# A change to a kernel

A Trainium2 kernel in Tile. Each change is traced through the code before it is run; then its result is given, and at the end why.

## The inputs

From the reference program:

~~~python
kernel_name = 'mk_gps_d4_gnn_r32_3acf6d'
~~~

The reference program's inputs, by name, type and shape:

~~~text
x: float32 [3125, 256]
src: int32 [50000]
dst: int32 [50000]
edge_weight: float32 [50000]
node_vec: float32 [3125]
L0_gnn_weight: float32 [256, 256]
L0_gnn_bias: float32 [256]
L0_mix_Wq: float32 [256, 256]
L0_mix_bq: float32 [256]
L0_mix_Wk: float32 [256, 256]
L0_mix_bk: float32 [256]
L0_mix_Wv: float32 [256, 256]
L0_mix_bv: float32 [256]
L0_mix_Wo: float32 [256, 256]
L0_mix_bo: float32 [256]
L0_mix_W1: float32 [256, 1024]
L0_mix_b1: float32 [1024]
L0_mix_W2: float32 [1024, 256]
L0_mix_b2: float32 [256]
L0_mix_ln1_g: float32 [256]
L0_mix_ln1_b: float32 [256]
L0_mix_ln2_g: float32 [256]
L0_mix_ln2_b: float32 [256]
L0_ffn_Wr: float32 [256, 8]
L0_ffn_br: float32 [8]
L0_ffn_W1: float32 [8, 256, 256]
L0_ffn_b1: float32 [8, 256]
L0_ffn_g1: float32 [8, 256]
L0_ffn_be1: float32 [8, 256]
L0_ffn_m1: float32 [8, 256]
L0_ffn_v1: float32 [8, 256]
L0_ffn_W2: float32 [8, 256, 256]
L0_ffn_b2: float32 [8, 256]
L0_ffn_g2: float32 [8, 256]
L0_ffn_be2: float32 [8, 256]
L0_ffn_m2: float32 [8, 256]
L0_ffn_v2: float32 [8, 256]
L0_ffn_Wo: float32 [8, 256, 256]
L0_ffn_bo: float32 [8, 256]
L1_gnn_W1: float32 [512, 256]
L1_gnn_a_src1: float32 [1, 4, 128]
L1_gnn_a_dst1: float32 [1, 4, 128]
L1_gnn_b1: float32 [512]
L1_gnn_W2: float32 [256, 512]
L1_gnn_a_src2: float32 [1, 1, 256]
L1_gnn_a_dst2: float32 [1, 1, 256]
L1_gnn_b2: float32 [256]
L1_mix_kln_weight: float32 [8, 1, 32]
L1_mix_kln_bias: float32 [8, 1, 32]
L1_mix_vln_weight: float32 [8, 1, 32]
L1_mix_vln_bias: float32 [8, 1, 32]
L1_ffn_Wr: float32 [256, 8]
L1_ffn_W1s: float32 [256, 1024]
L1_ffn_b1s: float32 [1024]
L1_ffn_W2s: float32 [1024, 256]
L1_ffn_b2s: float32 [256]
L1_ffn_W1p: float32 [8, 256, 1024]
L1_ffn_b1p: float32 [8, 1024]
L1_ffn_W2p: float32 [8, 1024, 256]
L1_ffn_b2p: float32 [8, 256]
L2_gnn_W1: float32 [256, 256]
L2_gnn_a_src1: float32 [4, 64]
L2_gnn_a_dst1: float32 [4, 64]
L2_gnn_b1: float32 [256]
L2_gnn_W2: float32 [256, 256]
L2_gnn_a_src2: float32 [1, 256]
L2_gnn_a_dst2: float32 [1, 256]
L2_gnn_b2: float32 [256]
L2_mix_t: float32 [4]
L2_mix_w_qkv: float32 [256, 384]
L2_mix_mem_kv: float32 [2, 4, 32, 4]
L2_mix_w_out: float32 [128, 256]
L2_mix_b_out: float32 [256]
L2_mix_g_out: float32 [256]
L2_mix_g_pre: float32 [256]
L2_ffn_attention_mask: float32 [8, 1, 1, 128]
L2_ffn_wr: float32 [256, 1]
L2_ffn_br: float32 [1]
L2_ffn_w1: float32 [256, 1024]
L2_ffn_b1: float32 [1024]
L2_ffn_w2: float32 [1024, 256]
L2_ffn_b2: float32 [256]
L3_gnn_gat_w: float32 [256, 256]
L3_gnn_gat_a_src: float32 [4, 64]
L3_gnn_gat_a_tgt: float32 [4, 64]
L3_gnn_gat_b: float32 [256]
L3_gnn_ln_local_g: float32 [256]
L3_gnn_ln_local_b: float32 [256]
L3_gnn_ln_global_g: float32 [256]
L3_gnn_ln_global_b: float32 [256]
L3_gnn_ln2_g: float32 [256]
L3_gnn_ln2_b: float32 [256]
L3_gnn_in_proj_w: float32 [512, 256]
L3_gnn_conv_w: float32 [256, 4]
L3_gnn_conv_b: float32 [256]
L3_gnn_x_proj_w: float32 [48, 256]
L3_gnn_dt_proj_w: float32 [256, 16]
L3_gnn_dt_proj_b: float32 [256]
L3_gnn_A_log: float32 [256, 16]
L3_gnn_D_param: float32 [256]
L3_gnn_out_proj_w: float32 [256, 256]
L3_gnn_wl: float32 [256, 256]
L3_gnn_wg: float32 [256, 256]
L3_gnn_ff1_w: float32 [512, 256]
L3_gnn_ff1_b: float32 [512]
L3_gnn_ff2_w: float32 [256, 512]
L3_gnn_ff2_b: float32 [256]
L3_mix_Wq: float32 [256, 256]
L3_mix_Wk: float32 [256, 256]
L3_mix_Wv: float32 [256, 256]
L3_mix_Wm: float32 [256, 256]
L3_mix_W1: float32 [512, 512]
L3_mix_W2: float32 [512, 256]
L3_mix_g1: float32 [256]
L3_mix_b1: float32 [256]
L3_mix_g2: float32 [256]
L3_mix_b2: float32 [256]
L3_ffn_gate_w: float32 [256, 8]
L3_ffn_gate_b: float32 [8]
L3_ffn_w1: float32 [8, 256, 1024]
L3_ffn_b1: float32 [8, 1024]
L3_ffn_w2: float32 [8, 1024, 256]
L3_ffn_b2: float32 [8, 256]
~~~

## The kernel

This version passes the check below. Parts that the changes do not touch are left out, as marked.

~~~python
from contextlib import ExitStack
from itertools import chain
import numpy as np
import concourse.bacc as bacc
import concourse.bass as bass
import concourse.tile as tile
from concourse import mybir
from concourse.bass_utils import run_bass_kernel_spmd
from concourse.masks import make_identity
F32 = mybir.dt.float32
BF16 = mybir.dt.bfloat16
I32 = mybir.dt.int32
AF = mybir.ActivationFunctionType
ALU = mybir.AluOpType
AX = mybir.AxisListType
PSUM = bass.MemoryType.PSUM
DRAM = bass.MemoryType.DRAM
N = 3125
D = 256
E = 50000
P = 125
NT = N // P
KC = D // 128
NG = 5
GB = NT // NG
GW = GB * P
EC = E // P
# ... lines 28 to 32 left out
SLOT = 128
# ... lines 34 to 47 left out
BLK = 2 * P
MAXB = (2 * N + 8 * (BLK - 1)) // BLK
OFTEN = 29
CAP = 489
GROUPS = [(g, min(4, NT - g)) for g in range(0, NT, 4)]
# ... lines 53 to 67 left out
class Net:
    def __init__(self, tc, ins):
        self.tc, self.nc, self.ins = tc, tc.nc, ins
# ... lines 71 to 76 stand in the diff
    def evac(self, out, in_):
        self.flip ^= 1
        if self.flip:
            self.nc.vector.tensor_copy(out, in_)
        else:
            self.nc.scalar.copy(out, in_)
    def weight(self, pool, name, tag=None, view=None):
        ap = self.ins[name] if view is None else view
        k, m = ap.shape
        t = pool.tile([128, k // 128, m], F32, name=tag or name)
        self.nc.sync.dma_start(t, ap.rearrange("(c p) m -> p c m", p=128))
        return t
    def rows(self, pool, name, parts=P, tag=None, view=None):
        ap = self.ins[name] if view is None else view
        m = ap.shape[-1]
        wide = 1 if parts == 1 else 128
        t = pool.tile([wide, m], F32, name=tag or name)
        self.nc.sync.dma_start(t, bass.AP(tensor=ap.tensor, offset=ap.offset, ap=[[0, wide], [1, m]]))
        return t[:parts]
    def parts(self, pool, name):
        nc = self.nc
        x = self.rows(pool, name, 3)
        part = pool.tile([3, x.shape[-1]], BF16, name=name + "_3")
        below = pool.tile([3, 2], F32, name=name + "_b")
        for k in range(2):
            nc.vector.tensor_scalar(below[:, k:k + 1], self.diff[:3, :1], -0.5 - k, None, op0=ALU.is_lt)
            nc.vector.tensor_copy(part, x)
            taken = pool.tile(list(part.shape), F32, name=name + "_t")
            nc.vector.tensor_scalar(taken, part, below[:, k:k + 1], None, op0=ALU.mult)
            nc.vector.tensor_sub(x, x, taken)
        nc.vector.tensor_copy(part, x)
        return part
# ... lines 109 to 115 left out
        shape = list(v.shape)
# ... lines 117 to 124 left out
    def norm_stats(self, pool, x, nt, eps, tag):
        nc = self.nc
        st = pool.tile([P, nt, 6], F32, name=f"{tag}_st")
        mv = pool.tile([P, nt, 2], F32, name=f"{tag}_mv")
        for i in range(nt):
            nc.vector.bn_stats(st[:, i, :], x[:, i, :])
            nc.vector.bn_aggr(mv[:, i, :], st[:, i, :])
        ve = pool.tile([P, nt], F32, name=f"{tag}_ve")
        nc.vector.tensor_scalar(ve, mv[:, :, 1], eps, None, op0=ALU.add)
        rs = pool.tile([P, nt], F32, name=f"{tag}_rs")
        self.rsqrt(pool, rs, ve, tag)
        return mv, rs
    def normed(self, pool, out, x, nt, eps, tag, g=None, b=None):
        nc = self.nc
        mv, rs = self.norm_stats(pool, x, nt, eps, tag)
# ... lines 140 to 145 left out
    def turn(self, psum, out, x, nt, chunks=KC, evac=None):
        for c in range(chunks):
            ps = psum.tile([128, 512], F32, name="ps_turn", tag="mm")
            for j in range(nt):
                self.nc.tensor.transpose(ps[:, j * P:(j + 1) * P], x[:, j, c * 128:(c + 1) * 128],
                                         self.ident[:P, :P])
            (evac or self.evac)(out[:, c, :], ps[:, :nt * P])
# ... lines 153 to 160 left out
    def product(self, ps, lhsT, rhs):
        n = len(lhsT)
        for k in range(n):
            self.nc.tensor.matmul(ps, lhsT[k], rhs[k], start=(k == 0), stop=(k == n - 1))
# ... lines 165 to 176 left out
        self.ident = c.tile([128, 128], F32, name="ident")
        make_identity(nc, self.ident)
        self.X = c.tile([P, NT, D], F32, name="X")
        self.halves(nc.scalar, self.X, self.ins["x"].rearrange("(i p) d -> p i d", p=P))
        self.ones = c.tile([1, 128], F32, name="ones")
# ... lines 182 to 198 left out
        self.listed = c.tile([1, 1], F32, name="listed")
# ... lines 200 to 206 left out
        shape = list(x.shape)
        whole = pool.tile(shape, I32, name=f"{tag}_i")
        nc.vector.tensor_scalar(whole, x, 1.0 / n, 0.25 / n, op0=ALU.mult, op1=ALU.add)
        part = pool.tile(shape, F32, name=f"{tag}_f")
# ... lines 211 to 216 left out
        nc.vector.scalar_tensor_tensor(r, low, float(n), rest, op0=ALU.mult, op1=ALU.add)
    def marks(self, out, values, first, op=ALU.is_equal):
        p, k, w, _ = out.shape
# ... lines 220 to 233 left out
        self.banks = self.sums.enter_context(self.pool("adj_bank", 3, PSUM))
# ... lines 235 to 240 left out
        count = tp.tile([128, 128], F32, name="count")
        nc.gpsimd.iota(count, pattern=[[1, 128]], base=0, channel_multiplier=0,
                       allow_small_or_imprecise_dtypes=True)
        self.count = count
# ... lines 245 to 259 left out
        ps = self.few.tile([128, 512], F32, name="few")
# ... lines 261 to 263 left out
            before = self.found2.tile([P, step // 2, TURNS + 1, 2], BF16, name="before")
# ... lines 265 to 276 left out
        later = tp.tile([NT, NT], F32, name="later")
        nc.vector.tensor_scalar(later, self.diff[:NT, :NT], 0.0, None, op0=ALU.is_gt)
        ps = self.few.tile([128, 512], F32, name="few")
# ... lines 280 to 314 left out
        shape = [P, SC, SLOT]
        held, code = (tp.tile(shape, F32, name=n) for n in ("held", "code"))
# ... lines 317 to 320 left out
        nc.vector.scalar_tensor_tensor(held, dest, 0.0, held, op0=ALU.is_ge, op1=ALU.mult)
        total = tp.tile([P, 1], F32, name="total")
# ... lines 323 to 337 left out
        ps = self.few.tile([128, 512], F32, name="few")
# ... lines 339 to 349 left out
                x = wp.tile([P, 4, D], F32, name="xn")
# ... lines 351 to 359 left out
        ps = self.few.tile([128, 512], F32, name="few")
# ... lines 361 to 393 left out
        shape = [128, LB, SLOT]
        held, dest = (tp.tile(shape, F32, name=n) for n in ("l_held", "l_dest"))
        total = tp.tile([128, 1], F32, name="l_total")
# ... lines 397 to 399 left out
        nc.vector.scalar_tensor_tensor(held, dest, 0.0, held, op0=ALU.is_ge, op1=ALU.mult)
        nc.vector.scalar_tensor_tensor(held, dest, P - 0.5, held, op0=ALU.is_lt, op1=ALU.mult,
                                       accum_out=total)
        nc.vector.scalar_tensor_tensor(dest, dest, 1.0, held, op0=ALU.add, op1=ALU.mult)
# ... lines 404 to 424 left out
        ps = self.few.tile([128, 512], F32, name="few")
# ... lines 426 to 432 left out
        steps = pool.tile([128, 128], BF16, name="steps")
        nc.gpsimd.iota(steps, pattern=[[1, 128]], base=0, channel_multiplier=0,
                       allow_small_or_imprecise_dtypes=True)
# ... lines 436 to 472 left out
        rows = self.adj_rows().rearrange("(h l) d -> l h d", l=P)
# ... lines 474 to 545 left out
            later = ap.tile([P, EC], F32, name="later")
# ... lines 547 to 582 left out
    def layer_input(self, pool=None, xn=None, xnt=None, pp=None):
        if pool is not None:
            xn = pool.tile([P, NT, D], F32, name="XN")
            xnt = pool.tile([128, KC, N], F32, name="XNT")
        with self.pool("li", 2) as wp, ExitStack() as es:
            pp = pp or es.enter_context(self.pool("li_ps", 4, PSUM))
            for g, n in GROUPS:
                self.normed(wp, xn[:, g:g + n, :], self.X[:, g:g + n, :], n, 1e-5, "li")
                self.turn(pp, xnt[:, :, g * P:(g + n) * P], xn[:, g:g + n, :], n)
        return xn, xnt
# ... lines 593 to 600 left out
    def outward(self, *args):
        self.through(self.outward_steps(*args))
    def hidden_steps(self, psum, out, w1, xt, chunks, func, bias=None, scale=None):
# ... lines 604 to 614 left out
    def outward_steps(self, psum, ht, w2, chunks, n, use, bias=None):
# ... lines 616 to 682 left out
    def attention_heads(self, qp, pp, qs, kvs, n):
        nc = self.nc
        o = qp.tile([P, 4, D], F32, name="heads")
        for j in range(n):
            ps = pp.tile([128, 512], F32, name="ps_heads", tag="mm")
            both = ps[:P, :KC * 132].rearrange("p (c f) -> p c f", c=KC)
            for c in range(KC):
                nc.tensor.matmul(both[:, c, :], qs[c][:, j * P:(j + 1) * P], kvs[:, c, :],
                                 start=True, stop=True)
            r = qp.tile([P, KC, 4], F32, name="r", bufs=2)
            nc.vector.tensor_scalar(r, both[:, :, 128:], 1e-6, None, op0=ALU.add)
            nc.vector.reciprocal(r, r)
            nc.vector.tensor_mul(o[:, j, :].rearrange("p (c h d) -> p c h d", c=KC, h=4),
# ... lines 696 to 720 stand in the diff
        b = pool.tile([8, D], F32, name=name)
        nc.sync.dma_start(b, self.ins[name])
        for i in tiles:
            ps = psum.tile([128, 512], F32, name="ps_wt", tag="mm")
            nc.tensor.transpose(ps[:8, :P], w[:, i, :], self.ident[:P, :P])
            wt = pool.tile([8, P], F32, name="wt", bufs=2)
            self.evac(wt, ps[:8, :P])
            ps = psum.tile([128, 512], F32, name="ps_eb", tag="mm")
# ... lines 729 to 731 left out
    def l0_mix(self, xnt):
        nc = self.nc
        with ExitStack() as es:
# ... lines 735 to 740 left out
            g1, c1, g2, c2 = (self.rows(wp, "L0_mix_" + k) for k in ("ln1_g", "ln1_b", "ln2_g", "ln2_b"))
# ... lines 742 to 744 left out
            bo, b2 = (self.parts(wp, "L0_mix_" + k) for k in ("bo", "b2"))
            ones = wp.tile([3, P], BF16, name="ones3")
# ... lines 747 to 772 left out
                    x = kp.tile([P, D], F32, name="xn")
# ... lines 774 to 778 left out
            def close(g, n, h, x1):
                def second(j, ps):
                    nc.vector.tensor_add(x1[:, j, :], ps, x1[:, j, :])
                yield from self.outward_steps(pp, h, w2, 8, n, second, (ones, b2))
                z = kp.tile([P, 4, D], F32, name="z", tag="norm")
                self.centred(kp, z[:, :n, :], x1[:, :n, :], n, "n2")
                z = z[:, :n, :]
                nc.gpsimd.tensor_mul(z, z, g2[:, None, :].to_broadcast([P, n, D]))
                nc.gpsimd.tensor_add(z, z, c2[:, None, :].to_broadcast([P, n, D]))
                nc.gpsimd.tensor_add(self.X[:, g:g + n, :], self.X[:, g:g + n, :], z)
# ... lines 789 to 817 left out
        pre = pool.tile([P, NT], F32, name="pre")
        self.nc.vector.tensor_scalar(pre, self.outdeg, 1.0, None, op0=ALU.max)
# ... lines 820 to 863 left out
    def l0_gnn(self, project, rest, xnt, tp):
        nc = self.nc
        with ExitStack() as es:
# ... lines 867 to 870 left out
            bias = self.rows(wp, "L0_gnn_bias")
            h = project()
            for g in range(NG):
                acc = [pp.tile([128, 512], F32, name=f"agg{b}") for b in range(GB)]
                beyond = kp.tile([P, GB, D + 1], F32, name="beyond", bufs=2)
                self.halves(nc.scalar, beyond, rest[g * GW:(g + 1) * GW, :].rearrange("(b p) d -> p b d", p=P))
                for s in range(NT):
# ... lines 878 to 880 left out
                    nc.scalar.copy(few, a)
                    for b in range(GB):
# ... lines 883 to 892 stand in the diff
                    self.rsqrt(kp, post, post, "post")
                    t = kp.tile([P, D], F32, name="t")
                    nc.vector.scalar_tensor_tensor(t, total[:, :D], post, bias,
                                                   op0=ALU.mult, op1=ALU.add)
                    nc.gpsimd.tensor_add(self.X[:, i, :], self.X[:, i, :], t)
                for b0, n in ((0, 3), (3, 2)):
                    i = g * GB + b0
                    x = kp.tile([P, 3, D], F32, name="xn", bufs=1)
                    self.centred(kp, x[:, :n, :], self.X[:, i:i + n, :], n, "li")
                    self.turn(tp, xnt[:, :, i * P:(i + n) * P], x[:, :n, :], n)
    def load_edges(self, out, matrix, s, g):
        self.halves(self.nc.sync, out, matrix[s * P:(s + 1) * P, g * GW:(g + 1) * GW])
    @staticmethod
    def halves(queue, out, in_):
        queue.dma_start(out[:EVEN], in_[:EVEN])
        queue.dma_start(out[EVEN:], in_[EVEN:])
    def l0_ffn(self, lp, xnt, arrive):
        nc = self.nc
        pre = "L0_ffn_"
        with ExitStack() as es:
            sp = es.enter_context(self.pool("f0"))
            wp = es.enter_context(self.pool("f0_w", 2))
            kp = es.enter_context(self.pool("f0_k", 2))
# ... lines 916 to 923 stand in the diff
                b, g, be, m, v = (self.cols(sp, pre + t + k) for t in ("b", "g", "be", "m", "v"))
                s = sp.tile(list(v.shape), F32, name="bn_s" + k)
# ... lines 926 to 931 left out
                scale.append(s)
                bias.append(b)
# ... lines 934 to 937 left out
            for turn in turns:
                for e in range(8):
# ... lines 940 to 943 left out
                    for g, n in turn:
# ... lines 945 to 949 left out
                        self.hidden(pp, h2[:, :, :w], w2, [h1[:, c, :w] for c in range(KC)],
                                    KC, AF.Relu, bias[1][:, ce], scale[1][:, ce])
                        def use(j, ps):
                            x = self.X[:, g + j, :]
                            nc.vector.scalar_tensor_tensor(x, ps, prob[:, g + j, e:e + 1], x,
                                                           op0=ALU.mult, op1=ALU.add)
                        self.outward(lp, h2, wo, KC, n, use)
                        if e == 1:
                            for _ in range(n):
                                next(more)
                    next(beside, None)
                    if e % 2:
# ... lines 962 to 967 stand in the diff
    def layer0(self):
        over = ExitStack()
        with self.under_way:
# ... lines 971 to 973 left out
            for k, _ in enumerate(self.l0_mix(self.xnt0)):
                if k in (6, 18):
                    next(lists, None)
                for _ in range(2 if k >= NT and k % 3 else 1):
                    next(fill, None)
            self.through(fill)
            self.filling.close()
            self.sums.close()
            lp = over.enter_context(self.pool("out_ps", 3, PSUM))
            project = lambda pool: self.l0_gnn_project(pool, self.xnt0, *scaled, lp)
            left = self.nc.values_load(self.left[0:1, 0:1], min_val=0, max_val=1)
            with self.tc.If(left > 0):
# ... lines 986 to 992 stand in the diff
        self.blank_rows()
        begun = self.begun = ExitStack()
# ... lines 995 to 1001 stand in the diff
        self.begun_with = wp, acc, xnt
    def folded(self, pool, w, chunks, heads, names, out):
        nc = self.nc
        m = w.shape[-1]
        for k, name in enumerate(names):
            a = self.rows(pool, name, 128, tag=f"fold_a{k}")
            for c in range(chunks):
                t = pool.tile([128, m], F32, name="fold_t", bufs=2)
# ... lines 1010 to 1016 stand in the diff
        cells = heads * (width + 1)
        full = pool.tile([P, NT, cells + (heads if listed else 0)], F32, name=f"{tag}_h")
        h = full[:, :, :cells].rearrange("p i (h c) -> p i h c", h=heads)
# ... lines 1020 to 1028 stand in the diff
                self.product(ps[:P, :m], xs, [w[:, c, :] for c in range(KC)])
                nc.scalar.copy(h[:, i, :, :width], ps[:P, :m].rearrange("p (h c) -> p h c", h=heads))
# ... lines 1031 to 1036 stand in the diff
        with ExitStack() as es:
            mp = es.enter_context(self.pool("gm_m", 4))
            rp = es.enter_context(self.pool("gm_r", 2))
            pp = es.enter_context(self.pool("gm_ps", 4, PSUM))
            self.edge_max(mp, rp, pp, top, al, heads, loops)
        return top
    def edge_max(self, mp, rp, pp, top, al, heads, loops):
        nc = self.nc
        for g in range(NG):
            run = rp.tile([P, heads, GW], F32, name="run")
# ... lines 1047 to 1083 left out
    def gat_sum(self, h, al, c, heads, width, loops, use, spare=2):
        nc = self.nc
        per = min(512 // (width + 1), heads)
        banks = -(-GB * heads // per)
# ... lines 1088 to 1094 left out
            part = sp.tile([P, NT, 3, heads], F32, name="part")
# ... lines 1096 to 1100 left out
                rows = lp.tile([P, 2, heads, GW], F32, name="rows")
# ... lines 1102 to 1111 left out
                def parts(b):
                    return lambda hd: (acc(b, hd)[:, :width], acc(b, hd)[:, width:])
# ... lines 1114 to 1142 left out
    def gat_spans(self, pool, al, heads, listed=False):
# ... lines 1144 to 1163 left out
        nc.vector.tensor_reduce(most, wide, axis=AX.X, op=ALU.max)
# ... lines 1165 to 1169 left out
    def gat(self, h, al, heads, width, loops, use, eps=0.0):
# ... lines 1171 to 1187 left out
    def gat_factors(self, sp, far, al, heads, out=None):
# ... lines 1189 to 1191 left out
        pre = sp.tile([P, NT, heads], F32, name="gpre")
# ... lines 1193 to 1195 left out
        nc.scalar.activation(pre, over, AF.Exp, scale=0.2)
        nc.scalar.activation(over if out is None else out, over, AF.Exp, scale=0.8)
# ... lines 1198 to 1201 left out
        nc.scalar.activation(mine, mine, AF.Exp, scale=-0.8)
        return mine, over, pre
    def gat_lists(self, far, full, h, al, heads, width, loops, use, plan):
# ... lines 1205 to 1214 left out
        with ExitStack() as es:
# ... lines 1216 to 1305 left out
                rows = rp.tile([P, heads, w], F32, name="rows")
# ... lines 1307 to 1348 left out
                turned = mp.tile([128, most * SLOT], BF16, name="turned")
# ... lines 1350 to 1390 left out
            parts = sp.tile([P, NT, 3, heads], BF16, name="parts")
# ... lines 1392 to 1419 left out
            for k, (d, j0) in enumerate(batches):
# ... lines 1421 to 1442 left out
                w = kp.tile([SLOT, batch, heads], F32, name="weight")
# ... lines 1444 to 1460 left out
                if j0 + m == n:
                    if narrow:
# ... lines 1463 to 1470 left out
                        waiting.append(by_tile(x, 0, d, den))
# ... lines 1472 to 1482 left out
        banks = -(-GB * heads // per)
# ... lines 1484 to 1506 left out
            ahead = lp.tile([P, heads, GW], F32, name="rows")
# ... lines 1508 to 1515 left out
                def parts(b):
                    return lambda hd: (acc(b, hd)[:, :width], acc(b, hd)[:, width:])
# ... lines 1518 to 1538 left out
                        ahead = lp.tile([P, heads, GW], F32, name="rows")
# ... lines 1540 to 1555 left out
        pp = es.enter_context(self.pool("gf_ps", 2, PSUM))
# ... lines 1557 to 1579 left out
                rows.append(lp.tile([P, most], F32, name="rows"))
# ... lines 1581 to 1658 left out
    def outcome(steps):
        while True:
            try:
                next(steps)
            except StopIteration as end:
                return end.value
    @staticmethod
    def through(steps):
        for _ in steps or ():
            pass
    def elu(self, pool, x, tag, bufs=None):
# ... lines 1670 to 1673 left out
        nc.scalar.activation(m, m, AF.Copy, bias=-1.0)
        yield
        nc.vector.scalar_tensor_tensor(x, x, 0.0, m, op0=ALU.max, op1=ALU.add)
    def last_weights(self, pool, prefix, wide):
        chunks = wide // 128
        w2 = pool.tile([128, chunks, D + 2], F32, name="w2a")
        self.nc.sync.dma_start(w2[:, :, :D], self.ins[prefix + "W2"].rearrange("(c p) m -> p c m", p=128))
        b1 = self.rows(pool, prefix + "b1")
        with self.pool("tg_f") as fp:
            self.folded(fp, w2[:, :, :D], chunks, 1, [prefix + "a_src2", prefix + "a_dst2"], w2[:, :, D:])
        return w2, b1
# ... lines 1685 to 1737 left out
        self.nc.vector.scalar_tensor_tensor(out, acc, factor, self.heads32, op0=ALU.mult, op1=ALU.mult)
    def l1_mix_begin(self, es, temporary):
        pre = "L1_mix_"
        wp = es.enter_context(self.pool("m1_w", side="right"))
        kp = temporary.enter_context(self.pool("m1", 2, side="right"))
        cp = es.enter_context(self.pool("m1_acc", 1, PSUM, "right"))
        gains = [self.rows(wp, pre + k) for k in ("kln_weight", "kln_bias", "vln_weight", "vln_bias")]
        return wp, kp, cp.tile([128, KC, 256], F32, name="kv"), gains
    def l1_arrive(self, pp, g, n, first, last, xnt, kp, acc, gains):
        nc = self.nc
        kw, kb, vw, vb = gains
        X, out = self.X[:, g:g + n, :], kp.tile([P, 4, D], F32, name="xn")[:, :n, :]
# ... lines 1750 to 1756 left out
        mean, var, std = (kp.tile([P, 32], F32, name=k)[:, :m] for k in ("mean", "var", "std"))
        xc = kp.tile([P, 32, 32], F32, name="xc", bufs=1)[:, :m, :]
        sq = kp.tile([P, 32, 32], F32, name="sq", tag="k", bufs=1)[:, :m, :]
        nc.vector.tensor_reduce(mean, x, axis=AX.X, op=ALU.add)
# ... lines 1761 to 1764 left out
        nc.vector.tensor_reduce(var, sq, axis=AX.X, op=ALU.add)
        nc.vector.tensor_scalar(var, var, 1.0 / 31, 1e-30, op0=ALU.mult, op1=ALU.max)
        nc.scalar.activation(std, var, AF.Sqrt)
        nc.vector.reciprocal(mean, std)
        nc.vector.tensor_mul(mean, mean, var)
        nc.vector.tensor_add(std, std, mean)
# ... lines 1771 to 1776 left out
        v = kp.tile([P, 4, D], F32, name="v", bufs=1)
        for o, w, b in ((k, kw, kb), (v, vw, vb)):
# ... lines 1779 to 1784 stand in the diff
                nc.tensor.matmul(acc[:, c, :128], k[:, j, cs], v[:, j, cs],
                                 start=(g + j == first and c == 0), stop=(g + j == last),
                                 skip_group_check=True)
        yield
    def l1_mix_end(self, wp, acc, xnt):
        nc = self.nc
        with self.pool("m1_ps", 4, PSUM) as pp:
            kv = wp.tile([128, KC, 128], F32, name="kvn")
            for c in range(KC):
                self.head_mask_scaled(kv[:, c, :], acc[:, c, :128], 1.0 / N)
# ... lines 1795 to 1818 left out
    def l1_ffn(self, given):
        nc = self.nc
        pre = "L1_ffn_"
        with ExitStack() as es:
            sp = es.enter_context(self.pool("f1"))
            put = [sp.tile([P, NT], I32, name=f"put{k}") for k in range(2)]
            part = sp.tile([P, 2 * MAXB], F32, name="part")
            index = sp.tile([P, 2 * MAXB], I32, name="index")
# ... lines 1827 to 1831 left out
            with ExitStack() as es2:
# ... lines 1833 to 1874 left out
                for g, n in GROUPS:
# ... lines 1876 to 1879 left out
                    def use(j, ps):
# ... lines 1881 to 1884 left out
            gp = es.enter_context(self.pool("f1_g", 5))
# ... lines 1886 to 1899 left out
            def block(b, x, w1, w2, b1):
# ... lines 1901 to 1905 left out
                def keep(j, ps):
                    nc.scalar.activation(y[:, j, :], ps, AF.Copy, scale=part[:, 2 * b + j:2 * b + j + 1])
                    stores.append(self.scatter(out, index[:, 2 * b + j:2 * b + j + 1], y[:, j, :]))
                self.outward(pp, h, w2, 8, 2, keep)
# ... lines 1910 to 1916 left out
            total = nc.values_load(filled[0:1, 0:1], min_val=0, max_val=MAXB)
            with self.tc.If(total > OFTEN):
# ... lines 1919 to 1931 stand in the diff
        both = pool.tile([P, NT, 8], F32, name="both")
        nc.vector.tensor_scalar(first, rank, 0.0, None, op0=ALU.is_equal)
        nc.vector.tensor_scalar(both, rank, 2.0, None, op0=ALU.is_lt)
        nc.vector.tensor_mul(prob, prob, both)
        total = pool.tile([P, NT], F32, name="total")
        nc.vector.tensor_reduce(total, prob, axis=AX.X, op=ALU.add)
        nc.vector.reciprocal(total, total)
        nc.vector.tensor_mul(prob, prob, total[:, :, None].to_broadcast([P, NT, 8]))
# ... lines 1940 to 1952 left out
        steps = pool.tile([P, NT // 2 + 1], F32, name="steps")
# ... lines 1954 to 1959 left out
        count = pool.tile([P, 8], F32, name="blocks")
# ... lines 1961 to 1964 left out
        turns = pool.tile([P, MAXB], F32, name="turns")
# ... lines 1966 to 1990 left out
    def blank(self, rows, count, parts=8):
        nc = self.nc
        with self.pool("blank") as zp:
            width = count // 128
            zero = zp.tile([128, width // parts], F32, name="zero")
            nc.gpsimd.memset(zero, 0.0)
            zv = rows.rearrange("r d -> (r d)").rearrange("(b p f) -> b p f", b=parts, p=128)
            for b in range(parts):
                (nc.sync, nc.scalar)[b % 2].dma_start(zv[b], zero)
    def blank_rows(self):
        self.rows1 = self.dram.tile([MAXB * BLK, D + 4], F32, name="f1_rows")
        self.out1 = self.dram.tile([2 * N + MAXB * BLK, D], F32, name="f1_out")
        self.blank(self.rows1, MAXB * BLK * (D + 4), 10)
    def layer1(self):
        wp, acc, xnt = self.begun_with
        pre = "L1_gnn_"
# ... lines 2007 to 2033 stand in the diff
            cp = es.enter_context(self.pool("m2_acc", 1, PSUM))
            wqkv = self.weight(wp, pre + "w_qkv")
# ... lines 2036 to 2042 stand in the diff
            for c in range(KC):
                nc.vector.tensor_scalar(wqkv[:, c, :], wqkv[:, c, :], gp[:, c:c + 1], None, op0=ALU.mult)
# ... lines 2045 to 2054 stand in the diff
                    i = g + j
                    ps = pp.tile([128, 512], F32, name="ps_qkv", tag="mm")
                    self.product(ps[:P, :384], [xnt[:, c, i * P:(i + 1) * P] for c in range(KC)],
                                 [wqkv[:, c, :] for c in range(KC)])
# ... lines 2059 to 2068 stand in the diff
                nc.scalar.activation(q[:, :n], q[:, :n], AF.Exp)
                nc.vector.tensor_reduce(m[:, :n], q[:, :n], axis=AX.X, op=ALU.add)
# ... lines 2071 to 2081 stand in the diff
            ps = pp.tile([128, 512], F32, name="ps_kr", tag="mm")
            nc.tensor.transpose(ps[:, :128], km[:, 0:1].to_broadcast([128, 128]), self.ident)
# ... lines 2084 to 2087 left out
            for t in range(2):
                ps = pp.tile([128, 512], F32, name="ps_mem", tag="mm")
                nc.tensor.transpose(ps[:4, :128], mem[:, t, :], self.ident)
# ... lines 2091 to 2093 left out
            nc.scalar.activation(mk, mk, AF.Exp)
            acc = cp.tile([128, 512], F32, name="ctx")
            nc.tensor.matmul(acc[:, :129], mk, mt[:, 1, :], start=True, stop=False)
            for g, n in GROUPS:
                kg = k[:, g:g + n, :]
                nc.vector.tensor_sub(kg, kg, kr[:P, None, :].to_broadcast([P, n, 128]))
                nc.scalar.activation(kg, kg, AF.Exp)
                for j in range(n):
                    nc.tensor.matmul(acc[:, :129], k[:, g + j, :], v[:, g + j, :],
                                     start=False, stop=(g + j == NT - 1))
# ... lines 2104 to 2126 stand in the diff
        self.spread(psum, [(row[:, g:g + n, :], [key[:, g + j:g + j + 1] for j in range(n)])
                           for g, n in GROUPS])
        count = pool.tile([P, NT, 3], F32, name="place_n")
        ones = pool.tile([P, P], F32, name="place_1")
        nc.vector.memset(count, 0.0)
        nc.gpsimd.memset(ones, 1.0)
        equal = ALU.is_ge if before == ALU.is_gt else ALU.is_le
        for i in range(NT):
# ... lines 2135 to 2137 left out
            def tally(o, x, op, w, slot):
                nc.vector.scalar_tensor_tensor(o, x, k, w, op0=op, op1=ALU.mult,
                                               accum_out=count[:, i, slot:slot + 1])
# ... lines 2141 to 2145 left out
    def l2_ffn(self, given):
        nc = self.nc
        pre = "L2_ffn_"
        with ExitStack() as es:
            sp = es.enter_context(self.pool("f2"))
            xn = sp.tile([P, NT, D], F32, name="XN")
# ... lines 2152 to 2157 left out
            wr = self.weight(sp, pre + "wr")
            b1 = self.cols(sp, pre + "b1")
            b2 = self.rows(sp, pre + "b2")
            br = self.rows(sp, pre + "br")
# ... lines 2162 to 2174 left out
            for g, n in GROUPS:
# ... lines 2176 to 2179 left out
                def use(j, ps):
# ... lines 2181 to 2185 left out
                self.outward(pp, h, w2, 8, n, use)
    def layer2(self):
        pre = "L2_gnn_"
        with self.pool("g2_h2") as low:
            last = self.last_terms(low)
# ... lines 2191 to 2198 stand in the diff
    def centred(self, pool, out, x, n, tag):
        nc = self.nc
        mv, rs = self.norm_stats(pool, x, n, 1e-5, tag)
        mean = pool.tile([P, n], F32, name=f"{tag}_mr")
        nc.vector.scalar_tensor_tensor(mean, mv[:, :, 0], -1.0, rs, op0=ALU.mult, op1=ALU.mult)
        for i in range(n):
            nc.scalar.activation(out[:, i, :], x[:, i, :], AF.Identity, bias=mean[:, i:i + 1],
                                 scale=rs[:, i:i + 1])
    def l3_mix_weights(self, wp):
        pre = "L3_mix_"
        return ([self.weight(wp, pre + k) for k in ("Wq", "Wm", "W1", "W2")]
                + [self.cols(wp, pre + k) for k in ("g1", "b1")] + [self.rows(wp, pre + "g2")])
    def l3_mix(self, weights, kvs, pp, xt):
        nc = self.nc
        wq, wm, w1, w2, g1, c1, g2 = weights
# ... lines 2214 to 2310 left out
    def l3_mamba(self, xs, ys, beside):
        nc = self.nc
        pre = "L3_gnn_"
        S = 16
# ... lines 2315 to 2536 left out
    def peak(self, keep, pool, pk, al, heads):
        nc = self.nc
        far, near = self.gat_spans(keep, al, heads, True)
        K = PEAKS
# ... lines 2541 to 2926 left out
~~~

## The check

Each version is built for the chip and then run in the instruction-level simulator with its race detector on. The run must end, and the outputs must be finite and agree with the reference within bounds. A version can fail by a data race, a semaphore race, a deadlock, NaN or inf, wrong values, a read of memory that it has not written, or a refusal by the build. The simulator fills memory that was never written with NaN and refuses most reads of bytes that still belong to an earlier tile. Tile gives a tile its slot at its first write; tiles of one tag take their slots in the order in which the code first writes them, while other ready work may be reordered; a deadlock over slots is found when the kernel is built.

## Change 1, to the kernel above

~~~diff
--- before.py
+++ after.py
@@ -71,6 +71,8 @@
         self.flip = 0
     def pool(self, name, bufs=1, space=None, side=None):
         kw = {} if space is None else {"space": space}
+        if space != DRAM:
+            kw["reuse_waits"] = "tile"
         if side is not None:
             kw["side"] = side
         return self.tc.tile_pool(name=name, bufs=bufs, **kw)
@@ -696,25 +698,27 @@
                                  both[:, :, :128].rearrange("p c (h d) -> p c h d", h=4),
                                  r[:, :, :, None].to_broadcast([P, KC, 4, 32]))
         return o
-    def probabilities(self, pool, psum, xnt, wr, br=None):
-        nc = self.nc
-        p = pool.tile([P, NT, 8], F32, name="prob")
+    def probabilities(self, pool, psum, xnt, wr, br=None, p=None, g=0, n=NT):
+        nc = self.nc
+        if p is None:
+            p = pool.tile([P, NT, 8], F32, name="prob")
         ps = psum.tile([128, 512], F32, name="ps_router", tag="mm")
-        for i in range(NT):
-            self.product(ps[:P, i * 8:(i + 1) * 8], [xnt[:, c, i * P:(i + 1) * P] for c in range(KC)],
+        for i in range(n):
+            self.product(ps[:P, i * 8:(i + 1) * 8], [xnt[:, c, (g + i) * P:(g + i + 1) * P] for c in range(KC)],
                          [wr[:, c, :] for c in range(KC)])
-        logits = ps[:P, :NT * 8].rearrange("p (i e) -> p i e", e=8)
+        logits = ps[:P, :n * 8].rearrange("p (i e) -> p i e", e=8)
+        part = p[:, g:g + n, :]
         if br is None:
-            nc.vector.tensor_copy(p, logits)
+            nc.vector.tensor_copy(part, logits)
         else:
-            nc.vector.tensor_add(p, logits, br[:, None, :].to_broadcast([P, NT, 8]))
-        m = pool.tile([P, NT], F32, name="prob_m")
-        nc.vector.tensor_reduce(m, p, axis=AX.X, op=ALU.max)
-        nc.vector.tensor_sub(p, p, m[:, :, None].to_broadcast([P, NT, 8]))
-        nc.scalar.activation(p, p, AF.Exp)
-        nc.vector.tensor_reduce(m, p, axis=AX.X, op=ALU.add)
+            nc.vector.tensor_add(part, logits, br[:, None, :].to_broadcast([P, n, 8]))
+        m = pool.tile([P, n], F32, name="prob_m")
+        nc.vector.tensor_reduce(m, part, axis=AX.X, op=ALU.max)
+        nc.vector.tensor_sub(part, part, m[:, :, None].to_broadcast([P, n, 8]))
+        nc.scalar.activation(part, part, AF.Exp)
+        nc.vector.tensor_reduce(m, part, axis=AX.X, op=ALU.add)
         nc.vector.reciprocal(m, m)
-        nc.vector.tensor_mul(p, p, m[:, :, None].to_broadcast([P, NT, 8]))
+        nc.vector.tensor_mul(part, part, m[:, :, None].to_broadcast([P, n, 8]))
         return p
     def expert_bias(self, pool, psum, w, name, tiles):
         nc = self.nc
@@ -883,10 +887,12 @@
                         for k in range(3):
                             nc.tensor.matmul(acc[b][:P, :D + 1], few[:, b * P:(b + 1) * P], h[k][:, s, :],
                                              start=(s == 0 and k == 0), stop=(s == NT - 1 and k == 2))
+                totals = kp.tile([P, GB, D + 1], F32, name="total", bufs=1)
+                for b in range(GB):
+                    nc.vector.tensor_add(totals[:, b, :], acc[b][:P, :D + 1], beyond[:, b, :])
                 for b in range(GB):
                     i = g * GB + b
-                    total = kp.tile([P, D + 1], F32, name="total")
-                    nc.vector.tensor_add(total, acc[b][:P, :D + 1], beyond[:, b, :])
+                    total = totals[:, b, :]
                     post = kp.tile([P, 1], F32, name="post")
                     nc.vector.tensor_scalar(self.entered[:, i:i + 1], total[:, D:], 0.5, None, op0=ALU.is_gt)
                     nc.vector.tensor_scalar(post, total[:, D:], 1.0, None, op0=ALU.max)
@@ -916,8 +922,12 @@
             pp = es.enter_context(self.pool("f0_ps", 4, PSUM))
             wr = self.weight(sp, pre + "Wr")
             br = self.rows(sp, pre + "br")
-            prob = self.probabilities(sp, pp, xnt, wr, br)
-            turns = [[GROUPS[-1], GROUPS[0]]] + [[group] for group in GROUPS[1:-1]]
+            prob = sp.tile([P, NT, 8], F32, name="prob")
+            turns = [[GROUPS[0]], [GROUPS[-1], GROUPS[1]]] + [[group] for group in GROUPS[2:-1]]
+            def route(turn):
+                for g, n in turn:
+                    self.probabilities(kp, pp, xnt, wr, br, prob, g, n)
+            route(turns[0])
             more = self.expert_bias(sp, pp, prob, pre + "bo", [g + j for turn in turns for g, n in turn for j in range(n)])
             scale, bias = [], []
             for k in ("1", "2"):
@@ -962,6 +972,8 @@
                         d = next(tiles, None)
                         if d is not None:
                             self.edge_marks(mk, d, *needs)
+                    if e == 5 and turn is not turns[-1]:
+                        route(turns[turns.index(turn) + 1])
                 self.through(beside)
                 beside = chain.from_iterable(arrive(pp, g, n) for g, n in turn)
             self.through(beside)
@@ -986,7 +998,12 @@
                 self.any_adjacency()
                 with self.pool("g0_r") as hp:
                     self.l0_rest(project(hp), self.rest)
+            ready = self.ready = ExitStack()
+            rp = ready.enter_context(self.pool("g1_w", side="right"))
+            weights = self.last_weights(rp, "L1_gnn_", 512)
             turned = ExitStack()
+            gp = turned.enter_context(self.pool("g1_p", side="right"))
+            self.ready_with = weights, self.project_weights(gp, "L1_gnn_", "W1", 4, ("a_src1", "a_dst1"))
             xnt = turned.enter_context(self.pool("in0f", side="right")).tile([128, KC, N], F32, name="XNT")
             with self.pool("g0_h") as hp:
                 self.l0_gnn(lambda: project(hp), self.rest, xnt, lp)
@@ -995,7 +1012,7 @@
         begun.push(turned)
         temporary = ExitStack()
         wp, kp, acc, gains = self.l1_mix_begin(begun, temporary)
-        ends = GROUPS[-1][0], GROUPS[-2][0] + GROUPS[-2][1] - 1
+        ends = GROUPS[0][0], GROUPS[-2][0] + GROUPS[-2][1] - 1
         self.l0_ffn(lp, xnt, lambda pp, g, n: self.l1_arrive(pp, g, n, *ends, xnt, kp, acc, gains))
         temporary.close()
         over.close()
@@ -1010,7 +1027,15 @@
                 nc.vector.tensor_mul(t, w[:, c, :], a)
                 nc.vector.tensor_reduce(out[:, c, k * heads:(k + 1) * heads],
                                         t.rearrange("p (h c) -> p h c", h=heads), axis=AX.X, op=ALU.add)
-    def gat_project(self, pool, xnt, prefix, wname, heads, names, tag, listed=False):
+    def gat_project(self, *args):
+        return self.outcome(self.project_steps(*args))
+    def project_weights(self, pool, prefix, wname, heads, names):
+        w = self.weight(pool, prefix + wname)
+        wa = pool.tile([128, KC, 2 * heads], F32, name="wa")
+        with self.pool("gp_f") as fp:
+            self.folded(fp, w, KC, heads, [prefix + k for k in names], wa)
+        return w, wa
+    def project_steps(self, pool, xnt, prefix, wname, heads, names, tag, listed=False, weights=None):
         nc = self.nc
         m = self.ins[prefix + wname].shape[-1]
         width = m // heads
@@ -1020,9 +1045,8 @@
         al = pool.tile([P, NT, 2 * heads], F32, name=f"{tag}_al")
         nc.gpsimd.memset(h[:, :, :, width:width + 1], 1.0)
         with self.pool("gp") as wp, self.pool("gp_ps", 3, PSUM) as pp:
-            w = self.weight(wp, prefix + wname)
-            wa = wp.tile([128, KC, 2 * heads], F32, name="wa")
-            self.folded(wp, w, KC, heads, [prefix + k for k in names], wa)
+            w, wa = weights or self.project_weights(wp, prefix, wname, heads, names)
+            yield
             for i in range(NT):
                 xs = [xnt[:, c, i * P:(i + 1) * P] for c in range(KC)]
                 ps = pp.tile([128, 512], F32, name="ps_h", tag="mm")
@@ -1031,6 +1055,7 @@
                 ps = pp.tile([128, 512], F32, name="ps_al", tag="mm")
                 self.product(ps[:P, :2 * heads], xs, [wa[:, c, :] for c in range(KC)])
                 nc.scalar.copy(al[:, i, :], ps[:P, :2 * heads])
+                yield
         return (full, h) if listed else h, al
     def gat_max(self, pool, al, heads, loops):
         top = pool.tile([P, NT, heads], F32, name="top")
@@ -1779,6 +1804,7 @@
             nc.vector.tensor_mul(o[:, :n, :], y, w[:, None, :].to_broadcast([P, n, D]))
             nc.gpsimd.tensor_add(o[:, :n, :], o[:, :n, :], b[:, None, :].to_broadcast([P, n, D]))
         yield
+        yield
         for j in range(n):
             for c in range(KC):
                 cs = slice(c * 128, (c + 1) * 128)
@@ -1919,13 +1945,16 @@
                 for b in range(OFTEN, MAXB):
                     block(b, *load(b))
             self.apart(stores, "rows of all pairs differ")
-            for i in range(NT):
-                y = gp.tile([P, 2, D], F32, name="yg")
-                self.halves((nc.sync, nc.scalar)[i % 2], y,
-                            out[:2 * N, :].rearrange("(k i p) d -> i p k d", k=2, p=P)[i])
-                x = self.X[:, i, :]
-                for k in range(2):
-                    nc.vector.tensor_add(x, x, y[:, k, :])
+    def l1_routed(self, pool, g, n):
+        nc = self.nc
+        for b in range(g, g + n, 2):
+            m = min(2, g + n - b)
+            y = pool.tile([P, 2, 2, D], F32, name="yg", tag="rows", bufs=3)
+            for j in range(m):
+                self.halves((nc.sync, nc.scalar)[j % 2], y[:, j],
+                            self.out1[:2 * N, :].rearrange("(k i p) d -> i p k d", k=2, p=P)[b + j])
+            nc.gpsimd.tensor_add(y[:, :m, 0, :], y[:, :m, 0, :], y[:, :m, 1, :])
+            nc.vector.tensor_add(self.X[:, b:b + m, :], self.X[:, b:b + m, :], y[:, :m, 0, :])
     def l1_route(self, pool, psum, prob, rank, put, ends, number, owner, filled):
         nc = self.nc
         first = pool.tile([P, NT, 8], F32, name="first")
@@ -2007,27 +2036,25 @@
         with self.pool("g1_h2") as low:
             last = self.last_terms(low)
             with self.pool("g1_h") as hp:
-                weights = self.last_weights(hp, pre, 512)
-                h, al = self.gat_project(hp, xnt, pre, "W1", 4, ("a_src1", "a_dst1"), "g1", True)
+                weights, projection = self.ready_with
+                h, al = self.gat_project(hp, xnt, pre, "W1", 4, ("a_src1", "a_dst1"), "g1", True, projection)
                 self.l1_mix_end(wp, acc, xnt)
                 self.begun.close()
                 self.gat_heads(weights, h, al, *last, 4, 128, False, 1e-16)
+            self.ready.close()
             self.l1_ffn(lambda xn, xnt: self.gat_last(pre, *last, False, 1e-16, xn, xnt))
-    def row_norm(self, pool, x, n, tag):
-        nc = self.nc
-        ss = pool.tile([P, n], F32, name=f"{tag}_ss")
-        sq = pool.tile([P, 4, D], F32, name="rn_sq", bufs=1)
-        r = pool.tile([P, n], F32, name=f"{tag}_r16")
-        for j in range(n):
-            nc.scalar.activation(sq[:, j, :], x[:, j, :], AF.Square, accum_out=ss[:, j:j + 1])
-        nc.vector.tensor_scalar(ss, ss, 1e-24, None, op0=ALU.max)
+    def row_scale(self, pool, ss, tag):
+        nc = self.nc
+        r = pool.tile(list(ss.shape), F32, name=f"{tag}_r16")
         self.rsqrt(pool, r, ss, tag)
         nc.vector.tensor_scalar(r, r, float(D) ** 0.5, None, op0=ALU.mult)
         return r
-    def l2_mix(self, xn, xnt, between):
+    def l2_mix(self, ip, project):
         nc = self.nc
         pre = "L2_mix_"
         with ExitStack() as es:
+            xn = ip.tile([P, NT, D], F32, name="XN")
+            xnt = ip.tile([128, KC, N], F32, name="XNT")
             wp = es.enter_context(self.pool("m2_w"))
             kp = es.enter_context(self.pool("m2", 2))
             pp = es.enter_context(self.pool("m2_ps", 4, PSUM))
@@ -2036,7 +2063,9 @@
             wout = wp.tile([128, D], F32, name="wout")
             nc.sync.dma_start(wout, self.ins[pre + "w_out"])
             gp = self.cols(wp, pre + "g_pre")
-            bo = self.rows(wp, pre + "b_out")
+            bo = self.parts(wp, pre + "b_out")
+            ones = wp.tile([3, P], BF16, name="ones3")
+            nc.vector.memset(ones, 1.0)
             go = self.rows(wp, pre + "g_out")
             mem = wp.tile([128, 2, 4], F32, name="mem")
             nc.sync.dma_start(mem, self.ins[pre + "mem_kv"].rearrange("k h d m -> (h d) k m"))
@@ -2045,10 +2074,26 @@
             k = wp.tile([P, NT, 128], F32, name="k")
             v = wp.tile([P, NT, 129], F32, name="v")
             qt = wp.tile([128, N], F32, name="qt")
-            kmax = wp.tile([P, 128], F32, name="kmax")
+            kmax = wp.tile([P, 4, 128], F32, name="kmax")
             nc.gpsimd.memset(v[:, :, 128:], 1.0)
-            for g, n in GROUPS:
-                r = self.row_norm(kp, xn[:, g:g + n, :], n, "pre")
+            def arrive(g, n):
+                self.l1_routed(kp, g, n)
+                x, out = self.X[:, g:g + n, :], xn[:, g:g + n, :]
+                mv, rs = self.norm_stats(kp, x, n, 1e-5, "li")
+                mean = kp.tile([P, n], F32, name="li_mr")
+                nc.vector.scalar_tensor_tensor(mean, mv[:, :, 0], -1.0, rs, op0=ALU.mult, op1=ALU.mult)
+                for j in range(n):
+                    nc.scalar.activation(out[:, j, :], x[:, j, :], AF.Identity, bias=mean[:, j:j + 1],
+                                         scale=rs[:, j:j + 1])
+                ss = kp.tile([P, n], F32, name="pre_ss")
+                nc.vector.tensor_mul(ss, rs, rs)
+                nc.vector.tensor_mul(ss, ss, mv[:, :, 1])
+                nc.vector.tensor_scalar(ss, ss, float(D), 1e-24, op0=ALU.mult, op1=ALU.max)
+                r = self.row_scale(kp, ss, "pre")
+                nc.gpsimd.tensor_add(x, x, out)
+                self.turn(pp, xnt[:, :, g * P:(g + n) * P], out, n)
+                return r
+            def keys(g, n, r):
                 q = kp.tile([P, 4, 4, 32], F32, name="q")
                 qv = q.rearrange("p i h d -> p i (h d)")
                 for j in range(n):
@@ -2059,10 +2104,10 @@
                     nc.scalar.activation(qv[:, j, :], ps[:P, :128], AF.Copy, scale=r[:, j:j + 1])
                     nc.vector.tensor_scalar(k[:, i, :], ps[:P, 128:256], r[:, j:j + 1], None, op0=ALU.mult)
                     nc.scalar.activation(v[:, i, :128], ps[:P, 256:384], AF.Copy, scale=r[:, j:j + 1])
-                    if i == 0:
-                        nc.vector.tensor_copy(kmax, k[:, i, :])
-                    else:
-                        nc.vector.tensor_max(kmax, kmax, k[:, i, :])
+                if g == 0:
+                    nc.gpsimd.tensor_copy(kmax, k[:, :4, :])
+                else:
+                    nc.vector.tensor_max(kmax[:, :n], kmax[:, :n], k[:, g:g + n, :])
                 m = kp.tile([P, 4, 4], F32, name="qm")
                 nc.vector.tensor_reduce(m[:, :n], q[:, :n], axis=AX.X, op=ALU.max)
                 nc.vector.tensor_sub(q[:, :n], q[:, :n], m[:, :n, :, None].to_broadcast([P, n, 4, 32]))
@@ -2071,11 +2116,34 @@
                 nc.vector.reciprocal(m[:, :n], m[:, :n])
                 nc.vector.tensor_scalar(m[:, :n], m[:, :n], 32 ** -0.5, None, op0=ALU.mult)
                 nc.vector.tensor_mul(q[:, :n], q[:, :n], m[:, :n, :, None].to_broadcast([P, n, 4, 32]))
+                return qv
+            steps = project(xnt)
+            held = None
+            result = []
+            def projected(count):
+                for _ in range(count):
+                    try:
+                        next(steps)
+                    except StopIteration as end:
+                        result.append(end.value)
+            def turned(g, n, qv):
                 self.turn(pp, qt[:, None, g * P:(g + n) * P], qv, n, 1)
-            h = between()
+            r = arrive(*GROUPS[0])
+            projected(1)
+            for i, (g, n) in enumerate(GROUPS):
+                later = arrive(*GROUPS[i + 1]) if i + 1 < len(GROUPS) else None
+                qv = keys(g, n, r)
+                if held:
+                    turned(*held)
+                held, r = (g, n, qv), later
+                projected(n)
+            turned(*held)
+            projected(1)
             km = wp.tile([128, 2], F32, name="km")
+            nc.vector.tensor_max(kmax[:, :2], kmax[:, :2], kmax[:, 2:])
+            nc.vector.tensor_max(kmax[:, 0], kmax[:, 0], kmax[:, 1])
             ps = pp.tile([128, 512], F32, name="ps_km", tag="mm")
-            nc.tensor.transpose(ps[:, :P], kmax, self.ident[:P, :P])
+            nc.tensor.transpose(ps[:, :P], kmax[:, 0], self.ident[:P, :P])
             nc.vector.tensor_reduce(km[:, 0:1], ps[:, :P], axis=AX.X, op=ALU.max)
             nc.vector.tensor_reduce(km[:, 1:2], mem[:, 0, :], axis=AX.X, op=ALU.max)
             nc.vector.tensor_max(km[:, 0:1], km[:, 0:1], km[:, 1:2])
@@ -2104,23 +2172,30 @@
             ctx = wp.tile([128, 128], F32, name="ctxn")
             nc.vector.reciprocal(km[:, 1:2], acc[:, 128:129])
             self.head_mask_scaled(ctx, acc[:, :128], km[:, 1:2])
-            nc.gpsimd.tensor_add(self.X, self.X, xn)
+            ps = pp.tile([128, 512], F32, name="ps_ctx", tag="mm")
+            nc.tensor.transpose(ps[:, :128], ctx, self.ident)
+            ctxt = wp.tile([128, 128], F32, name="ctxt")
+            nc.vector.tensor_copy(ctxt, ps[:, :128])
+            ps = pp.tile([128, 512], F32, name="ps_both", tag="mm")
+            nc.tensor.matmul(ps[:, :D], ctxt, wout, start=True, stop=True)
+            both = wp.tile([128, D], F32, name="both")
+            nc.vector.tensor_copy(both, ps[:, :D])
             for g, n in GROUPS:
-                w = n * P
-                ps = pp.tile([128, 512], F32, name="ps_o", tag="mm")
-                nc.tensor.matmul(ps[:, :w], ctx, qt[:, g * P:g * P + w], start=True, stop=True)
-                o = kp.tile([128, 4 * P], F32, name="o")
-                nc.scalar.copy(o[:, :w], ps[:, :w])
-                y = kp.tile([P, 4, D], F32, name="y")
+                y = kp.tile([P, 4, D], F32, name="y", tag="rows", bufs=3)
+                ss = kp.tile([P, n], F32, name="post_ss")
+                sq = kp.tile([P, D], F32, name="post_sq", bufs=1)
+                banks = []
                 def use(j, ps):
-                    nc.vector.tensor_add(y[:, j, :], ps, bo)
-                self.outward(pp, o[:, None, :], wout[:, None, :], 1, n, use)
-                r = self.row_norm(kp, y[:, :n, :], n, "post")
+                    banks.append(ps)
+                    nc.scalar.activation(sq, ps, AF.Square, accum_out=ss[:, j:j + 1])
+                self.outward(pp, qt[:, None, g * P:(g + n) * P], both[:, None, :], 1, n, use, (ones, bo))
+                nc.vector.tensor_scalar(ss, ss, 1e-24, None, op0=ALU.max)
+                r = self.row_scale(kp, ss, "post")
                 for j in range(n):
-                    nc.vector.scalar_tensor_tensor(y[:, j, :], y[:, j, :], r[:, j:j + 1], go,
+                    nc.vector.scalar_tensor_tensor(y[:, j, :], banks[j], r[:, j:j + 1], go,
                                                    op0=ALU.mult, op1=ALU.mult)
                 nc.gpsimd.tensor_add(self.X[:, g:g + n, :], self.X[:, g:g + n, :], y[:, :n, :])
-        return h
+        return result[0]
     def places(self, pool, psum, rank, key, before):
         nc = self.nc
         row = pool.tile([P, NT, P], F32, name="place_row")
@@ -2191,8 +2266,7 @@
             with self.pool("g2_h") as hp:
                 weights = self.last_weights(hp, pre, 256)
                 with self.pool("in2") as ip:
-                    xn, xnt = self.layer_input(ip)
-                    h, al = self.l2_mix(xn, xnt, lambda: self.gat_project(
+                    h, al = self.l2_mix(ip, lambda xnt: self.project_steps(
                         hp, xnt, pre, "W1", 4, ("a_src1", "a_dst1"), "g2", True))
                 self.gat_heads(weights, h, al, *last, 4, 64, True, 0.0)
             self.l2_ffn(lambda xn, xnt: self.gat_last(pre, *last, True, 0.0, xn, xnt))
~~~

### Trace

1. Hunks in order.
- `pool`: adds `reuse_waits="tile"` to all SBUF and PSUM pools.
- `probabilities`: takes an outer `p` and a group range; one "mm" bank, `prob_m`.
- `l0_gnn`: one `totals` [P,5,257] (5140 bytes, bufs 1) replaces `total`.
- `l0_ffn`: new turn order, routing per turn, `route` at `e == 5`.
- `layer0`: right-side pools `g1_w`, `g1_p`; `ends` starts at tile 0.
- `project_steps` becomes a generator; `project_weights` is split out.
- `l1_arrive`: one more yield.
- `l1_ffn`: final adds move to `l1_routed`, tag "rows".
- `layer1`: uses the early weights and closes `ready`.
- `l2_mix`: `arrive`, `keys`, `projected`, `turned`; `kmax` [P,4,128]; `both` = ctx·wout; PSUM banks held in `banks`; bias by `parts`.
- `layer2`: new call.

2. `reuse_waits="tile"`: no printed line says what the option means or whether the builder takes it. It alters how reuse of space is waited for, and no printed line shows a wrong wait. It stays an unknown.

3. Router. GROUPS is (0,4),(4,4),…,(20,4),(24,1), seven groups. `turns` is [G0],[G6,G1],[G2],[G3],[G4],[G5]: each group appears once. `route(turns[0])` fills prob tiles 0..3 before the loop; at `e == 5` of turn 0 tiles 24 and 4..7 are filled; in turn 4, tiles 20..23. Turn 5 skips by `turn is not turns[-1]`. Does anything read prob earlier? `prob[:, g + j, e:e + 1]` and `next(more)` at `e == 1` touch only the present turn, and `expert_bias` takes its tiles in turn order. Lines 934 to 937 are left out.

4. Is the `xnt` that `route` reads already overwritten by layer 1's input? `arrive` runs for a turn only after that turn ended (`beside = chain.from_iterable(... for g, n in turn)`, drained before replacement by `self.through(beside)`). At `e == 5` of turn 1, `beside` holds G0, while `route` reads G2. Disjoint columns, and the group being routed has not arrived.

5. The kv accumulation. Arrivals go G0, G6, G1..G5. `ends` is now 0 and 20+4-1 = 23. The first matmul into `acc` is tile 0, c 0, with start; c 1 then finds bits cleared by the bank-wide clear that the Trainium skill's PSUM page states, and overwrites. Tile 23 in G5 stops. Had `first` stayed 24, G6's start would clear G0's bits; the changed line prevents that. The extra yield moves only trace order; each generator ends before the next group's begins, so `v` and `sq` with bufs=1 do not interleave.

6. `l0_gnn`. `totals` is first written after all 25 s-trips; five adds read five banks and `beyond`. `totals[:, b, :]` is [P,257], so `total[:, D:]` is [P,1]. On the next g the single slot waits for the preceding `t` reads, which come earlier and need nothing from it. No cycle.

7. Early weights. Right stack: `g1_w`, `g1_p`, `in0f`, then `m1_w`, `m1`. `temporary.close()` drops `m1`; `begun.close()` drops `m1_w`, then `turned` (`in0f`, `g1_p`); `ready.close()` drops `g1_w`. That is last in, first out. `projection` is read in `gat_project`, before `begun.close()`; `weights` is passed to `gat_heads`, before `ready.close()`. Space: `w2a` 4·258·4 = 4128 bytes, `b1` 2048, W1 4096, `wa` 64, about 10.1 KiB more in layer 0's gnn and ffn. Too many tiles there are unseen to form the total.

8. Generator counts. `project_steps` yields once after the weights, then 25 times. `projected(1)` before the loop reaches the first yield; 4·6+1 = 25 trips follow; the last `projected(1)` raises StopIteration, and `result[0]` is `((full, h), al)`, which `h, al =` unpacks. `projected(4)` in trip 0 reads xnt tiles 0..3, turned by `arrive(*GROUPS[0])`. Pools `gp` and `gp_ps` open inside `kp` and close before it: nested. PSUM: 4 + 1 + 3 = 8 banks. Positional arguments in the `g1` call match the signature through `weights`; the keyword style of unprinted callers is not visible.

9. Slots in `kp` (2). Trip i: arrive(i+1) writes the r of i+1, keys(i) reads the r of i, then the q of i-1 is turned. At i+1 the third q needs the slot of q(i-1), released by the `turned` before it. `pre_r16` of i+2 needs r(i) released, and keys(i) came earlier. Both fit two slots.

10. `l1_routed`. `y[:, j]` is [P,2,D], matching `[b + j]` of the DRAM view. For (24,1), m = 1 and `y[:, :1, 0, :]`. Who writes the rows? The scatters into `out` in `l1_ffn`; that `out` is `self.out1` lies in left-out lines, though `blank_rows` names the tile `f1_out` with the 2N rows that the old read used. The reads come after the If block, and Tile orders DRAM tiles. X gets both halves before `norm_stats` reads it. Later "rows" tiles [P,4,D] are the same 4096 bytes.

11. Statistics. The old sum of squares of xn equals D·rs²·var, as xn has zero mean; the new code forms `ss` = rs·rs·var·256, clamped at 1e-24. Then `x += out` comes after the Identity reads, tracked through X. The old add of the whole of `xn` is removed, so it is added once.

12. `kmax`. Trip 0 copies four tiles on GpSimd, SBUF to SBUF; trips 1..5 take max over four; the last over `[:, :1]`. The fold :2 with 2:, then 0 with 1, leaves the maximum in `kmax[:, 0]` [P,128], transposed to `ps[:, :P]`.

13. `both`. `ctxt` = ctx.T, and matmul gives ctxt.T @ wout = ctx·wout. Old y = (ctx.T q).T wout = q.T ctx wout. Equal. lhsT `qt` slice is [128,1,n·P], as `o` was.

14. Can the held banks deadlock? With n = 4 and four "mm" slots, four outputs stay live until the `scalar_tensor_tensor` reads. `banks[0]`'s read depends on `ss` of the same group only; no fifth tile of the group is requested before. Whether `outward_steps` takes one tile per j is left out; its callback form `use(j, ps)` suits that. Operands: one PSUM input and `go` in SBUF, legal for VectorE. The Square on ScalarE and that read share a bank, which Tile serializes.

15. Bias. `parts` writes [3,256] BF16 and `ones` [3,125] is set by memset; the pair is used in `l0_mix` the same way. It reads `self.diff`, whose allocation is left out. Space in `l2_mix`: `kp` drops `o`, the double `y` and `rn_sq` (about 16 KiB) for 12 KiB of rows plus 1 KiB; `wp` grows about 5 KiB: near balance.

16. Weighing. No printed line yields a fault. The remaining risks are the space of step 7, the unseen `reuse_waits`, and `self.diff`. The riskiest new access is the delayed read of `banks[j]`, closed by four slots against n at most 4. The forecast is a pass.

Verdict before the run: it passes the check (chance of passing: 75 in 100).

### Result

The version passed the check. It also gave the right result on a Trainium2 chip.

## Why change 1 passed

A near version read memory that it had not written, or went out of bounds:

~~~text
RuntimeError: Attempt to read data for psum tensor kv_14333 (id: 504) accessed memory that's potentially conflicting with
  - ps_hidden_5055 (line 608, 
~~~

From that version to this one:

~~~diff
--- before.py
+++ after.py
@@ -1013,5 +1013,5 @@
         temporary = ExitStack()
         wp, kp, acc, gains = self.l1_mix_begin(begun, temporary)
-        ends = GROUPS[-1][0], GROUPS[-2][0] + GROUPS[-2][1] - 1
+        ends = GROUPS[0][0], GROUPS[-2][0] + GROUPS[-2][1] - 1
         self.l0_ffn(lp, xnt, lambda pp, g, n: self.l1_arrive(pp, g, n, *ends, xnt, kp, acc, gains))
         temporary.close()
~~~

The riskiest place is layer 1's `kv` accumulation. `acc` is `[128, KC, 256]` F32, 2048 bytes, one bank. The new `turns` begins with `[GROUPS[0]]`, so tile 0 reaches `l1_arrive` first. `ends = GROUPS[0][0], ...` makes `first` 0, so `start=(g + j == first and c == 0)` holds at the first matmul into the bank. By the Trainium skill's PSUM page that start clears the written-bits of the whole bank in the quadrants written, data untouched; `c == 1` then overwrites.

The near version differs only in `ends`: `GROUPS[-1][0]` is 24. Tile 0's matmul then has no start and accumulates onto what the bank still holds. The message says this: a read of `kv_14333` meets bytes of `ps_hidden_5055`. The pool of that tile is not printed; likely it had the same bank earlier. That it accumulates is the skill page's rule; the message shows the checker refusing the read of bytes that still belong to an earlier tile.

By the page, the chip in the near version would also lose tiles 0 to 3 when tile 24's start cleared the bits (not run). In the earlier kernel the old `ends` was right, because `turns` began with `[GROUPS[-1], GROUPS[0]]`: tile 24 came first.

The trace in hindsight. Step 5 decided it: it fixed arrival order and matched `first` to tile 0. Its hypothetical, G6's start clearing G0's bits, is true but comes later; the near run failed earlier, at a read of stale bytes, which the step did not name.

Step 13 is false in "as `o` was": `o` was always 4·125 = 500 wide, while the new slice is 125 wide in the last group.

The result settles the doubts on `reuse_waits`, space and `self.diff` (steps 2, 7, 15). Steps 3, 10, 14 and 15 rested partly on left-out lines.

To carry over. When a change reorders the groups that feed one PSUM accumulation, check that the matmul carrying `start` is still the first one issued into that bank, and that the stop index is still the last.
